# Two-layer graph attention network over 4096 nodes with dense adjacency

A Trainium2 kernel in raw Bass, and a series of changes to it. Each change is traced through the code, then its result is given.

Layer 0 runs over NC = 4 chunks of 1024 rows, and each chunk has U = 32 units, eight per head. A unit compares row scores in `s_rows` with column scores and leaves a byte mask in one of six slots of `ring`. DVE combines that mask with the adjacency bytes in `masks`, and PE multiplies it by weighted values split into three parts, accumulating in PSUM banks. Layer 1 repeats this in runs of 512 rows, and `Closing` normalises each run with square roots and a tanh supplied by ACT. A general path stands behind a flag for inputs outside the fast path's range. All order between engines comes from counted semaphores such as `unit_ready`, `unit_done`, `turned_out` and `s_in`, with `Chain` ordering dependent DVE steps.

## The inputs

The reference program's inputs, by name, type and shape:

~~~text
x: float32 [4096, 128]
adj: int32 [4096, 4096]
L0_gnn_W: float32 [128, 128]
L0_gnn_a: float32 [1, 4, 64]
L1_gnn_a: float32 [256, 1]
~~~

## The kernel

This version passes the check below. Parts that the changes do not touch are left out, as marked.

~~~python
import concourse.bass as bass
from concourse import mybir
from contextlib import ExitStack
F32, BF16, FP8, I32, U8, U16 = (mybir.dt.float32, mybir.dt.bfloat16, mybir.dt.float8e4, mybir.dt.int32, mybir.dt.uint8,
                                mybir.dt.uint16)
ALU = mybir.AluOpType
ACT = mybir.ActivationFunctionType
AXX = mybir.AxisListType.X
P = 128
SLOPE = 0.2
NEG_INF = 9.0e15
EPS = 1e-7
MAX_NORM = 1.0 - 0.001
LN_EPS = 1e-5
BANK = 512
PARTS = 3
TWO = 0x40
BOTH_SIGNS = float(0x8080)
ONE_TO_TWO = 8.0 / 7.0
LARGEST_SCORE = (40.0, 75.0)
LEAST_SCORE = (40.0, 100.0)
LARGEST_VARIANCE = 1e30
class Chain:
    def __init__(self, engine, semaphore):
        self.engine, self.semaphore, self.count = engine, semaphore, 0
    def post(self, instruction):
        self.count += 1
        instruction.then_inc(self.semaphore, 1)
        return self.count
    def need(self, count):
        self.engine.wait_ge(self.semaphore, count)
    def __call__(self, instruction):
        self.need(self.post(instruction))
def newton_root(step, root, square, scratch):
    e = step.engine
    step(e.tensor_scalar(root, root, 1e-30, None, ALU.max))
    step(e.reciprocal(scratch, root))
    step(e.tensor_tensor(scratch, scratch, square, ALU.mult))
    step(e.tensor_tensor(root, root, scratch, ALU.add))
    step(e.tensor_scalar(root, root, 0.5, None, ALU.mult))
def over(ap, tiles, width):
    return ap.rearrange("p (t o) -> p t o", o=1).broadcast_to([P, tiles, width])
def two_layer_gat(nc, x, adj, W, a0, a1, out):
    N, F = x.shape
    H, D = a0.shape[1], a0.shape[2] // 2
    T = N // P
    PAIRS = N // (2 * P)
# ... lines 48 to 50 left out
    def paired(ap):
        return ap.rearrange("p (q r) f -> p q (r f)", r=2)
    CT = 8
    C = CT * P
    NC = T // CT
    JU = 4
    UH = T // JU
    U = H * UH
    NB = CT // 2
    SLOTS, ABOVE_SLOTS = 6, 2
    K0 = D + 1
    K1 = F + 1
    W0 = 2 * PARTS * K0
    ON_ACT = [who == "A" for who in
              "VAVAAVAA" "AVAVAAVA" "AVAVAAVA" "AVAVAAVA"
              "AVAAVAAA" "AVAAVAAA" "AVAAVAAA" "AVAAVAAA"
              "AVAAVAAA" "AVAAVAAA" "AVAAVAAA" "AVAAVAAA"
              "AVAAVAAA" "AVAAVAAA" "AVAAVAAA" "AAAAVAAA"]
    DIRECT = [how == "D" for how in
              "DDDDDDDD" "DD-D----" "DD-D----" "DD-D----"
              "DD------" "DD------" "DD------" "DD------"
              "DD------" "DD------" "DD------" "DD------"
              "DD-DD-D-" "DD-DD-D-" "DD-DD-D-" "DD-D-D--"]
    GQ = 8
    QT = PAIRS // GQ
    Q = CT * QT
    QUARTERS = 4
    AHEAD = 4
    LAG = 4
    TAKE_AT = 1
    PIECES_AT = [3, 4, 5, 6, 11, 13]
    def groups_at(c, u):
        first, last = (12, 27) if c == 0 else (6, 27)
        if not first <= u <= last or c + 1 == NC:
            return range(0)
        n, k = last - first + 1, u - first
        return range(k * Q // n, (k + 1) * Q // n)
    RT = 4
    R = RT * P
    NR = T // RT
    GT = 8
    NG = T // GT
    W1 = 2 * PARTS * K1
    CHECKS = 32
    CHECK = N * N // P // 4 // CHECKS
    EARLY = T - CT
    score_rows = nc.dram_tensor("score_rows", (2 * H, N), F32, kind="Internal").ap()
    score_rows1 = nc.dram_tensor("score_rows1", (1, N), F32, kind="Internal").ap()
    general_rows1 = nc.dram_tensor("general_rows1", (1, N), F32, kind="Internal").ap()
    values_kept = nc.dram_tensor("values_kept", (P, T, F), F32, kind="Internal").ap()
    masks_kept = nc.dram_tensor("masks_kept", (NC, P, PAIRS, C // 2), I32, kind="Internal").ap()
    ctx = ExitStack()
    with ctx:
        def sb(name, shape, dt=F32, where=ctx):
            return where.enter_context(nc.sbuf_tensor(name, shape, dt))
        def sem(name):
            return ctx.enter_context(nc.semaphore(name))
        def sems(*names):
            return [sem(n) for n in names]
        ident = sb("ident", [P, P])
# ... lines 111 to 116 left out
        bank = [ctx.enter_context(nc.psum_tensor(f"bank{i}", [P, BANK], F32)) for i in range(8)]
# ... lines 118 to 155 left out
        def operand1(g, k, side):
            if g == 0:
                return late_operands[:, k, side * PARTS * K1:(side + 1) * PARTS * K1]
            if g == NG - 1:
                return last_operands[:, k, side * PARTS * K1:(side + 1) * PARTS * K1]
            return moving[:, PARTS * k:PARTS * (k + 1), 2 * (g - 1) + side, 0:K1]
        def three(ap):
            return ap if len(ap.shape) == 3 else ap.rearrange("p (q k) -> p q k", q=PARTS)
        def moving_part(g, side, q):
            if g == 0:
                return late_operands[:, :, (side * PARTS + q) * K1:(side * PARTS + q + 1) * K1]
            if g == NG - 1:
                return last_operands[:, :, (side * PARTS + q) * K1:(side * PARTS + q + 1) * K1]
            return moving[:, 0:PARTS * GT, 2 * (g - 1) + side, 0:K1].rearrange("p (t q) k -> p t q k", q=PARTS)[:, :, q, :]
# ... lines 170 to 176 left out
        def of_ring(*shape):
            size = 1
            for n in shape:
                size *= n
            lo = taken_at[0]
            taken_at[0] = lo + size
            assert taken_at[0] <= (SLOTS + ABOVE_SLOTS) * JU * C // 4
            return ring_f[:, lo:lo + size]
# ... lines 185 to 200 left out
        CB = len(check_in)
        s_rows1 = s_rows[:, 0, :].rearrange("p (y i) -> p y i", y=2)
        sides_of_run = [[masks[:, y, b * T * R:(b + 1) * T * R] for b in range(2)] for y in range(2)]
        def j_tile(half, k):
            return half.rearrange("p (q i r) -> p q i r", i=C, r=2)[:, k // 2, :, k % 2]
        def j_tile1(half, j):
            return half.rearrange("p (q i r) -> p q i r", i=R, r=2)[:, j // 2, :, j % 2]
        XPARTS = 4
        x_in = sems(*(f"x_in{k}" for k in range(XPARTS)))
        small_in, ident_zero, ident_ready, ones_ready, ident_b_ready = sems(
            "small_in", "ident_zero", "ident_ready", "ones_ready", "ident_b_ready")
        a_spread, dve_steps, proj_ready, weights_ready, transposed, T_copied, projected, taken = sems(
            "a_spread", "dve_steps", "proj_ready", "weights_ready", "transposed", "T_copied", "projected", "taken")
        s_spread, s_first, scores_turned, scores_copied, exp_given, scores_out, values_out = sems(
            "s_spread", "s_first", "scores_turned", "scores_copied", "exp_given", "scores_out", "values_out")
        cast_asked, cast_given, side_done, a1_taken, turned, turned_out, kept = sems(
            "cast_asked", "cast_given", "side_done", "a1_taken", "turned", "turned_out", "kept")
        quarter_in = sems("quarter_in0", "quarter_in1")
        adj_in = sems(*(f"adj_in{k}" for k in range(AHEAD)))
        s_in = sems("s_head_in0", "s_head_in1")
        s_read_act, s_read_dve = sems("s_read_act", "s_read_dve")
        signs_ready, compared, below_ready, unit_ready, unit_done, acc_ready, acc_taken = sems(
            "signs_ready", "compared", "below_ready", "unit_ready", "unit_done", "acc_ready", "acc_taken")
        elu_asked, elu_given = sems("elu_asked", "elu_given")
        roots_asked, roots_given, logs_asked, logs_given, scores1_ready, factors_asked, exp1_given, scores1_out = sems(
            "roots_asked", "roots_given", "logs_asked", "logs_given", "scores1_ready", "factors_asked", "exp1_given",
            "scores1_out")
        cast1_asked, cast1_given, moving1_ready = sems("cast1_asked", "cast1_given", "moving1_ready")
        mask_in = sems("mask_in0", "mask_in1")
        s_run_in = sems("s_run_in0", "s_run_in1")
        signs1_ready, below1_ready, group_ready, tile_ready, pair_taken = sems(
            "signs1_ready", "below1_ready", "group_ready", "tile_ready", "pair_taken")
        check_loaded = sems(*(f"check_loaded{n}" for n in range(CB)))
        check_done, odd_ready, odd_in, flag_ready = sems("check_done", "odd_ready", "odd_in", "flag_ready")
        turn_bank = [bank[4 + i] for i in range(4)]
        class Closing:
            def __init__(self, name, work, result, small, stats, mean_var, inv_std):
                self.work, self.result, self.small, self.stats, self.mean_var = work, result, small, stats, mean_var
                self.inv_std = inv_std
                self.asked, self.given, self.ready = sems(f"{name}_asked", f"{name}_given", f"{name}_ready")
                self.stored = sems(f"{name}_stored0", f"{name}_stored1")
                self.turns, self.answers, self.stores = 0, 0, [0, 0]
            def dve(self, step, v, e, lo=0, hi=RT):
                dve, y, tiles = step.engine, e % 2, hi - lo
                raw2, raw, scratch, norm, gain, big, root = (self.small[:, k, lo:hi] for k in range(7))
                work, result = self.work[:, lo:hi, :], self.result[:, y, lo:hi, :]
                before = self.turns
                self.turns += 3
                step(dve.tensor_tensor(work, v, v, ALU.mult))
                step(dve.reduce_sum(raw2, work, axis=AXX))
                dve.tensor_copy(norm, raw2).then_inc(self.asked, 1)
                dve.wait_ge(self.given, before + 1)
                newton_root(step, raw, raw2, scratch)
                step(dve.tensor_scalar(norm, raw, EPS, None, ALU.max))
                dve.tensor_copy(scratch, norm).then_inc(self.asked, 1)
                if e >= 2:
                    dve.wait_ge(self.stored[y], 16 * (e // 2))
                inv = self.inv_std[:, e * RT + lo:e * RT + hi]
                last = dve.tensor_tensor(result, feat[:, e * RT + lo:e * RT + hi, :], over(inv, tiles, F), ALU.mult)
                result_at = step.post(last)
                dve.wait_ge(self.given, before + 2)
                step(dve.reciprocal(scratch, norm))
                step(dve.tensor_tensor(gain, gain, scratch, ALU.mult))
                step(dve.tensor_tensor(norm, gain, raw, ALU.mult))
                step(dve.tensor_scalar(norm, norm, EPS, None, ALU.max))
                step(dve.tensor_scalar(big, norm, MAX_NORM, None, ALU.is_gt))
                step(dve.reciprocal(scratch, norm))
                step(dve.tensor_scalar(scratch, scratch, MAX_NORM, -1.0, ALU.mult, ALU.add))
                step(dve.tensor_tensor(scratch, scratch, big, ALU.mult))
                step(dve.tensor_scalar(scratch, scratch, 1.0, None, ALU.add))
                step(dve.tensor_tensor(gain, gain, scratch, ALU.mult))
                step(dve.tensor_tensor(work, v, over(gain, tiles, F), ALU.mult))
                step.need(result_at)
                step(dve.tensor_tensor(result, result, work, ALU.add))
# ... lines 275 to 279 left out
                step(last)
                dve.tensor_scalar(raw2, self.mean_var[:, lo:hi, 1], LN_EPS, None, ALU.add).then_inc(self.asked, 1)
                dve.wait_ge(self.given, before + 3)
                newton_root(step, root, raw2, scratch)
                step(dve.reciprocal(root, root))
# ... lines 285 to 288 left out
            def act(self, act, lo=0, hi=RT):
                raw2, raw, scratch, norm, gain, big, root = (self.small[:, k, lo:hi] for k in range(7))
                for to, frm, func in ((raw, norm, ACT.Sqrt), (gain, scratch, ACT.Tanh), (root, raw2, ACT.Sqrt)):
                    self.answers += 1
                    act.wait_ge(self.asked, self.answers)
                    act.activation(to, frm, func).then_inc(self.given, 1)
            def store(self, sp, e, lo=0, hi=RT):
                self.stores[e % 2] += 1
                sp.wait_ge(self.ready, sum(self.stores))
                sp.dma_start(out_rows[:, (e * RT + lo) // 2:(e * RT + hi) // 2, :], paired(self.result[:, e % 2, lo:hi, :]))\
                    .then_inc(self.stored[e % 2], 16)
            def all_stored(self, sp):
                for y in range(2):
                    sp.wait_ge(self.stored[y], 16 * self.stores[y])
        def roots_ask(step, rows, lo, hi, asked):
            dve = step.engine
            step(dve.tensor_scalar(rows[:, 0, lo:hi], var[:, lo:hi], LN_EPS, None, ALU.add))
            dve.tensor_scalar(rows[:, 1, lo:hi], var[:, lo:hi], float(F), None, ALU.mult).then_inc(asked, 1)
        def logs_ask(step, rows, inv_std, lo, hi, asked):
            dve = step.engine
            newton_root(step, rows[:, 2:4, lo:hi], rows[:, 0:2, lo:hi], rows[:, 4:6, lo:hi])
# ... lines 310 to 314 left out
            dve.tensor_scalar(plus, norm, 1.0, None, ALU.add)
            dve.tensor_scalar(minus, norm, -1.0, 1.0, ALU.mult, ALU.add).then_inc(asked, 1)
            step(dve.reciprocal(scratch, norm))
            step(dve.tensor_tensor(square, norm, norm, ALU.mult))
# ... lines 319 to 323 left out
        def gains(step, rows, inv_std, lo, hi, d1, s1, ready):
# ... lines 325 to 335 left out
            dve.tensor_tensor(s1[:, lo:hi], dots[:, 0, lo:hi], ratio, ALU.mult).then_inc(ready, 1)
        def hidden_sum(step, source, work, c):
            dve = step.engine
            flat = lambda ap: ap.rearrange("p t f -> p (t f)")
            mine = feat[:, c * CT:(c + 1) * CT, :]
            step(dve.scalar_tensor_tensor(out=flat(work), in0=flat(work), scalar=1.0, in1=flat(mine),
                                          op0=ALU.min, op1=ALU.add))
            return step.post(dve.scalar_tensor_tensor(out=flat(work), in0=flat(source), scalar=0.0, in1=flat(work),
                                                      op0=ALU.max, op1=ALU.add))
        def moments(step, work, stats):
            for t in range(CT):
                last = step.engine.bn_stats(stats[:, t, 0:6], work[:, t, :])
            return step.post(last)
        def centre(step, work, stats, mean_var, c):
            dve = step.engine
            for t in range(CT):
                last = dve.bn_aggr(mean_var[:, t, :], stats[:, t, 0:6])
            step(last)
            dve.tensor_copy(var[:, c * CT:(c + 1) * CT], mean_var[:, :, 1])
            return step.post(dve.tensor_tensor(feat[:, c * CT:(c + 1) * CT, :], work,
                                               mean_var[:, :, 0:1].broadcast_to([P, CT, F]), ALU.subtract))
        def dot(step, work, c, k):
            dve = step.engine
            a = a1_spread[:, k:k + 1, :].broadcast_to([P, CT, F])
            step(dve.tensor_tensor(work, feat[:, c * CT:(c + 1) * CT, :], a, ALU.mult))
            return step.post(dve.reduce_sum(dots[:, k, c * CT:(c + 1) * CT], work, axis=AXX))
        fast_closing = Closing("close", inv_std=inv_std, **fast_close)
        def load_quarter(pool, k):
            for q in range(NB):
                pool.dma_start(quarter[:, k % 2, :].rearrange("p (q r n) -> p q r n", r=2, n=C)[:, q, :, :],
                               adj_blocks[:, q, :, k * C:(k + 1) * C]).then_inc(quarter_in[k % 2], 16)
        def load_adj(pool, c, t):
            pool.dma_start(adj_tiles[:, t % AHEAD, :], adj_blocks[:, c * (CT // 2) + t // 2, t % 2, :])\
                .then_inc(adj_in[t % AHEAD], 16)
        def turn_quarter(pe, k):
            pe.wait_ge(quarter_in[k % 2], 16 * NB * (k // 2 + 1))
            src = quarter[:, k % 2, :].rearrange("p (t n) -> p t n", n=C).bitcast(BF16)
            for m in range(CT // 2):
# ... lines 374 to 377 left out
                for b in range(4):
                    for r in range(2):
                        last = pe.transpose(dst[:, (2 * b + r) * P:(2 * b + r + 1) * P],
                                            src[:, 2 * m + r, b * P:(b + 1) * P], ident_b[:, :])
                last.then_inc(turned, 1)
        def take_quarter(act, k, some=range(CT // 2)):
            for m in some:
                n = k * (CT // 2) + m
                act.wait_ge(turned, n + 1)
                dst = masks[:, 0, :].bitcast(U16).rearrange("p (j i) -> p j i", i=C)
                act.activation(dst[:, 4 * k:4 * k + 4, 2 * m * P:(2 * m + 2) * P],
                               turn_bank[n % 4][:, :].bitcast(U16).rearrange("p (j i) -> p j i", i=2 * P),
                               ACT.Copy, bias=BOTH_SIGNS, scale=ONE_TO_TWO).then_inc(turned_out, 1)
        def turn_group(pe, c, q):
            t = q // QT
            if q % QT == 0:
                pe.wait_ge(adj_in[t % AHEAD], 16 * ((c - 1) * (CT // AHEAD) + t // AHEAD + 1))
            pe.wait_ge(turned_out, c * Q + (q - 3))
            dst = turn_bank[q % 4][:, :].bitcast(BF16)
            src = adj_tiles[:, t % AHEAD, :].bitcast(BF16)
            for k in range(GQ):
                j = (q % QT) * GQ + k
                last = pe.transpose(dst[:, k * P:(k + 1) * P], src[:, j * P:(j + 1) * P], ident_b[:, :])
            last.then_inc(turned, 1)
        def take_group(act, c, q):
            t, j = q // QT, (q % QT) * GQ
            act.wait_ge(turned, c * Q + (q + 1))
            dst = masks[:, c % 2, :].bitcast(U16).rearrange("p (j i) -> p j i", i=C)
            act.activation(dst[:, j:j + GQ, t * P:(t + 1) * P],
                           turn_bank[q % 4][:, :].bitcast(U16).rearrange("p (j i) -> p j i", i=P),
                           ACT.Copy, bias=BOTH_SIGNS, scale=ONE_TO_TWO).then_inc(turned_out, 1)
        def weigh_values(dve, h):
            for b in range(2):
                dve.wait_ge(exp_given, b + 1)
                if h > 0:
                    dve.wait_ge(side_done, 2 * h)
                weight = (above_d, below_d)[b][:, h, :].rearrange("p (t o) -> p t o", o=1)
                dve.tensor_tensor(parts0[b][:, :, 0:D], values[:, :, h * D:(h + 1) * D],
                                  weight.broadcast_to([P, T, D]), ALU.mult)
                dve.tensor_copy(parts0[b][:, :, D:K0], weight).then_inc(cast_asked, 1)
        def take_high(dve, h):
            for b in range(2):
                dve.wait_ge(cast_given, 4 * h + b + 1)
                dve.tensor_tensor(parts0[b], parts0[b], all_columns[:, :, h, b, 0, :], ALU.subtract).then_inc(cast_asked, 1)
        def take_middle(dve, h):
            for b in range(2):
                dve.wait_ge(cast_given, 4 * h + 2 + b + 1)
                dve.tensor_tensor(all_columns[:, :, h, b, 2, :], parts0[b], all_columns[:, :, h, b, 1, :], ALU.subtract)\
                    .then_inc(side_done, 1)
        def round_part(act, h, q):
            for b in range(2):
                act.wait_ge(cast_asked, 4 * h + 2 * q + b + 1)
                act.activation(all_columns[:, :, h, b, q, :], parts0[b], ACT.Copy).then_inc(cast_given, 1)
        def act_count(c, u):
            return sum(ON_ACT[:c * U + u])
        def dve_count(c, u):
            return c * U + u - act_count(c, u)
        def below_slot(c, u):
            return ring[:, (c * U + u) % SLOTS, :]
        def above_count(c, u):
            return c * U + u - sum(DIRECT[:c * U + u])
        def above_slot(c, u):
            return ring[:, SLOTS + above_count(c, u) % ABOVE_SLOTS, :]
        by_above = [n for n in range(NC * U) if not DIRECT[n]]
        def wait_slot(engine, c, u):
            n = c * U + u - SLOTS
            if n >= 0:
                engine.wait_ge(unit_done, n + 1)
        def wait_above_slot(dve, c, u):
            n = above_count(c, u) - ABOVE_SLOTS
            if n >= 0:
                dve.wait_ge(unit_done, by_above[n] + 1)
        def wait_s(engine, c, u):
            h = u // UH
            if c == 0 and h < 2:
                engine.wait_ge(s_first, 2 * (h + 1))
            else:
                engine.wait_ge(s_in[h % 2], c * 32 + 16 * (h // 2))
        def act_unit(act, c, u):
# ... lines 457 to 467 left out
            if g == UH - 1:
                act.wait_ge(signs_ready, act_count(c, u + 1))
                act.sem_inc(s_read_act, 1)
        def dve_compare(dve, c, u):
            h, g = divmod(u, UH)
            wait_slot(dve, c, u)
            below = below_slot(c, u).bitcast(U8)
            for k in range(JU):
                j = g * JU + k
                last = dve.tensor_scalar(j_tile(below, k), s_rows[:, h % 2, :], neg_d[:, h, j:j + 1],
                                         float(TWO), ALU.is_lt, ALU.mult)
            last.then_inc(compared, 1)
        def dve_unit(dve, c, u):
            h, g = divmod(u, UH)
            if g == 0:
                wait_s(dve, c, u)
            compare_next = g + 1 < UH and not ON_ACT[c * U + u + 1]
            if compare_next and (c > 0 or h > 0):
                dve_compare(dve, c, u + 1)
            below = below_slot(c, u).bitcast(I32)
            m = masks[:, c % 2, :].bitcast(I32)[:, g * (JU * C // 4):(g + 1) * (JU * C // 4)]
            done = unit_ready if DIRECT[c * U + u] else below_ready
            if c == 0 and h == 0 and g % 2 == 0:
                dve.wait_ge(turned_out, (g // 2 + 1) * (Q // QUARTERS))
            elif c > 0 and u == 0:
                dve.wait_ge(turned_out, (c + 1) * Q)
            if ON_ACT[c * U + u]:
                dve.wait_ge(signs_ready, act_count(c, u + 1))
                dve.scalar_tensor_tensor(out=below, in0=below, scalar=1, in1=m, op0=ALU.logical_shift_right,
                                         op1=ALU.bitwise_and).then_inc(done, 1)
            else:
                dve.wait_ge(compared, dve_count(c, u + 1))
                dve.tensor_tensor(below, below, m, ALU.bitwise_and).then_inc(done, 1)
                if all(ON_ACT[c * U + u + 1:c * U + (h + 1) * UH]):
                    dve.sem_inc(s_read_dve, 1)
            if not DIRECT[c * U + u]:
                dve.wait_ge(below_ready, above_count(c, u + 1))
                wait_above_slot(dve, c, u)
                dve.tensor_tensor(above_slot(c, u).bitcast(I32), m, below, ALU.bitwise_xor).then_inc(unit_ready, 1)
            if compare_next and c == 0 and h == 0:
                dve_compare(dve, c, u + 1)
        def pe_unit(pe, c, u):
            h, g = divmod(u, UH)
            if c == 0 and g == 0:
                pe.wait_ge(side_done, 2 * (h + 1))
            pe.wait_ge(unit_ready, c * U + (u + 1))
# ... lines 514 to 538 left out
        def take_head(step, c, h):
            dve = step.engine
            for b in range(NB):
                dve.wait_ge(acc_ready, c * (H * NB) + (h * NB + b + 1))
                parts = bank[b][:, 0:2 * W0].rearrange("p (m q k) -> p m k q", q=PARTS, k=K0)
                dve.tensor_reduce(evac[:, 2 * b:2 * b + 2, :, :].rearrange("p t b k -> p (t b) k"), parts, axis=AXX,
                                  op=ALU.add).then_inc(acc_taken, 1)
            dve.wait_ge(acc_taken, c * (H * NB) + (h + 1) * NB)
            mine = slice(c * CT, (c + 1) * CT)
# ... lines 548 to 557 left out
        def elu_exp(act, c):
            act.wait_ge(elu_asked, c + 1)
            act.activation(work, attended, ACT.Exp).then_inc(elu_given, 1)
        def weigh_group(dve, g):
            sides = early_sides if g < 2 else late_sides
# ... lines 563 to 569 left out
        def take_high1(dve, g):
            sides = early_sides if g < 2 else late_sides
            for b in range(2):
                dve.wait_ge(cast1_given, 4 * g + b + 1)
                dve.tensor_tensor(sides[b], sides[b], moving_part(g, b, 0), ALU.subtract).then_inc(cast1_asked, 1)
        def take_middle1(dve, g):
            sides = early_sides if g < 2 else late_sides
            for b in range(2):
                dve.wait_ge(cast1_given, 4 * g + 2 + b + 1)
                dve.tensor_tensor(moving_part(g, b, 2), sides[b], moving_part(g, b, 1), ALU.subtract)\
                    .then_inc(moving1_ready, 1)
        def round_part1(act, g, q):
            sides = early_sides if g < 2 else late_sides
            for b in range(2):
                act.wait_ge(cast1_asked, 4 * g + 2 * q + b + 1)
                act.activation(moving_part(g, b, q), sides[b], ACT.Copy).then_inc(cast1_given, 1)
# ... lines 586 to 598 left out
        def split_group(dve, e, g):
# ... lines 600 to 607 left out
            dve.scalar_tensor_tensor(out=mine, in0=mine, scalar=1, in1=here, op0=ALU.logical_shift_right,
                                     op1=ALU.bitwise_and).then_inc(below1_ready, 1)
            dve.wait_ge(below1_ready, e * NG + (g + 1))
            dve.tensor_tensor(words(above, g * GT, GT), words(above, g * GT, GT), words(below, g * GT, GT),
                              ALU.bitwise_xor).then_inc(group_ready, 1)
        def evacuate_run(dve, e, lo=0, hi=RT):
            for t in range(lo, hi):
                dve.wait_ge(tile_ready, e * RT + (t + 1))
                for side in range(2):
                    parts = bank[2 * t + side][:, 0:PARTS * K1].rearrange("p (q k) -> p k q", q=PARTS)
                    last = dve.tensor_reduce(evac1[:, t, side, :], parts, axis=AXX, op=ALU.add)
                last.then_inc(pair_taken, 1)
        def finish_run(step, e, lo=0, hi=RT):
            dve = step.engine
            dve.wait_ge(pair_taken, e * RT + hi)
            mine = slice(e * RT + lo, e * RT + hi)
            dve.wait_ge(exp1_given, 4 if e < EARLY // RT else 8)
            flat = evac1[:, lo:hi, :, :].rearrange("p t b k -> p (t b) k")
            step(dve.tensor_tensor(flat, flat, over(factors1[:, mine, :].rearrange("p t b -> p (t b)"), 2 * (hi - lo), K1),
# ... lines 627 to 632 left out
        def check_part(dve, k):
            dve.wait_ge(check_loaded[k % CB], 16 * (k // CB + 1))
            dve.wait_ge(check_done, k + 1)
            dve.tensor_tensor(seen, seen, check_in[k % CB], ALU.bitwise_or).then_inc(check_done, 1)
        def begin_checks(dve):
            dve.memset(seen, 0)
            dve.memset(low_bits.bitcast(U8), 0x3F).then_inc(check_done, 1)
        def late_scores(sp, n):
            lo, hi = (0, EARLY) if n == 0 else (EARLY, T)
            sp.wait_ge(scores1_ready, n + 1)
            sp.dma_start(score_rows1[0:1, lo * P:hi * P].rearrange("o (t p) -> p (o t)", p=P), s1[:, lo:hi],
                         allow_slow_non_contiguous=True)\
                .then_inc(scores1_out, 16)
        def load_masks(sp, e):
            per = C // R
            words = slice((e % per) * R // 2, (e % per + 1) * R // 2)
            sp.dma_start(sides_of_run[e % 2][0].bitcast(I32).rearrange("p (q i) -> p q i", i=R // 2),
                         masks_kept[e // per, :, :, words]).then_inc(mask_in[e % 2], 16)
        kept_flat = masks_kept.rearrange("c p q i -> c p (q i)")
        def load_s1(sp, e):
            sp.dma_start(s_rows1[:, e % 2, :], score_rows1[0:1, e * R:(e + 1) * R].broadcast_to([P, R]))\
                .then_inc(s_run_in[e % 2], 16)
        def late_exp(act, n):
            lo, hi = (0, EARLY) if n == 0 else (EARLY, T)
            act.wait_ge(scores1_ready, n + 1)
            act.activation(above_d1[:, lo:hi], d1[:, lo:hi], ACT.Exp).then_inc(exp1_given, 1)
            act.activation(below_d1[:, lo:hi], d1[:, lo:hi], ACT.Exp, scale=SLOPE).then_inc(exp1_given, 1)
            act.wait_ge(factors_asked, n + 1)
            act.activation(factors1[:, lo:hi, 0], rows[:, 0, lo:hi], ACT.Exp, scale=1.0 - SLOPE).then_inc(exp1_given, 1)
            act.activation(factors1[:, lo:hi, 1], rows[:, 1, lo:hi], ACT.Exp, scale=SLOPE - 1.0).then_inc(exp1_given, 1)
        def raise_flag(step):
# ... lines 664 to 690 left out
            step(dve.tensor_reduce(odd[0:1, 0:1], odd_row[0:1, :], axis=AXX, op=ALU.max))
            dve.tensor_scalar(flag[0:1, 0:1], odd[0:1, 0:1], 1.0, None, ALU.is_gt).then_inc(flag_ready, 1)
            dve.wait_ge(flag_ready, 1)
        fast.close()
# ... lines 695 to 716 left out
        B = N // BANK
        def one(ap):
            return ap.rearrange("p a b -> p (a b)")
        def by_parity(ap):
            return ap[:, :].rearrange("p (q k r) -> p q r k", k=P, r=2)
        def in_tiles(ap):
            return ap[:, :].rearrange("p (q r k) -> p q r k", k=P, r=2)
        class General:
            def __init__(self, layer, heads, width, s_of):
                self.heads, self.width, self.s_of = heads, width, s_of
                self.loaded, self.adj_in, self.adj_used, self.chain, self.masked, self.expd = sems(
                    *(f"g_{n}{layer}" for n in ("loaded", "adj_in", "adj_used", "chain", "masked", "expd")))
                self.turned, self.turned_out, self.sums, self.normed, self.given = sems(
                    *(f"g_{n}{layer}" for n in ("turned", "turned_out", "sums", "normed", "given")))
# ... lines 731 to 741 left out
            def wait_loaded(self, engine):
                engine.wait_ge(self.loaded, 32 if self.heads > 1 else 16)
            def dve(self, dve):
                heads, width = self.heads, self.width
                dve.memset(rowwise[:, 3:4], 0.0).then_inc(self.adj_used, 1)
                self.wait_loaded(dve)
                with dve.Fori(0, PAIRS) as iq:
                    for r in range(2):
                        it = iq * 2 + r
                        dve.wait_ge(self.adj_in, it * 16 + 16)
                        dve.tensor_scalar(in_tiles(keep), by_parity(adj_tile), 0.0, None, ALU.is_gt).then_inc(self.chain, 1)
                        dve.tensor_scalar(in_tiles(away), by_parity(adj_tile), 0.0, -NEG_INF, ALU.is_le, ALU.mult)\
                            .then_inc(self.adj_used, 1)
                        for h in range(heads):
# ... lines 756 to 761 left out
                            dve.scalar_tensor_tensor(out=e_rows[:, :], in0=e_rows[:, :], scalar=SLOPE, in1=e_rows[:, :],
                                                     op0=ALU.mult, op1=ALU.max).then_inc(self.chain, 1)
                            dve.wait_ge(self.chain, c + 2)
                            dve.tensor_tensor(e_rows[:, :], e_rows[:, :], keep[:, :], ALU.mult).then_inc(self.chain, 1)
                            dve.wait_ge(self.chain, c + 3)
                            dve.wait_ge(self.adj_used, it + 2)
                            dve.tensor_tensor(e_rows[:, :], e_rows[:, :], away[:, :], ALU.add).then_inc(self.chain, 1)
                            dve.wait_ge(self.chain, c + 4)
                            dve.reduce_max(rowwise[:, 0:1], e_rows[:, :], axis=AXX).then_inc(self.chain, 1)
                            dve.wait_ge(self.chain, c + 5)
                            dve.tensor_scalar(rowwise[:, 1:2], rowwise[:, 0:1], -1.0, None, ALU.mult).then_inc(self.masked, 1)
                            dve.wait_ge(self.expd, q + 1)
                            dve.reciprocal(rowwise[:, 3:4], rowwise[:, 2:3]).then_inc(self.normed, 1)
                            for n in range(B):
                                dve.wait_ge(self.turned, q * B + (n + 1))
                                dve.tensor_copy(eT[:, n % 2, :], bank[n % 2][:, :]).then_inc(self.turned_out, 1)
                            dve.wait_ge(self.sums, q + 1)
                            dve.wait_ge(self.normed, q + 1)
                            dve.tensor_scalar(one(summed[:, bass.ds(it, 1), h * width:(h + 1) * width]),
                                              bank[2][:, 0:width], rowwise[:, 3:4], None, ALU.mult).then_inc(self.given, 1)
                dve.wait_ge(self.given, T * heads)
            def act(self, act):
                with act.Fori(0, T) as it:
                    for h in range(self.heads):
                        act.wait_ge(self.masked, it * self.heads + (h + 1))
                        act.activation(e_rows[:, :], e_rows[:, :], ACT.Exp, bias=rowwise[:, 1:2],
                                       accum_out=rowwise[:, 2:3]).then_inc(self.expd, 1)
            def pe(self, pe):
                heads, width = self.heads, self.width
                self.wait_loaded(pe)
                with pe.Fori(0, T) as it:
                    for h in range(heads):
                        q = it * heads + h
                        pe.wait_ge(self.expd, q + 1)
                        def turn(n):
                            for k in range(4):
                                j = 4 * n + k
                                last = pe.transpose(bank[n % 2][:, k * P:(k + 1) * P], e_rows[:, j * P:(j + 1) * P],
                                                    ident[:, :])
                            last.then_inc(self.turned, 1)
                        turn(0)
                        for n in range(B):
# ... lines 804 to 818 left out
        def flagged(engine):
            return engine.If(engine.value_load(flag[0:1, 0:1], min_val=0, max_val=1) > 0)
# ... lines 821 to 831 left out
        def general_vector(dve):
# ... lines 833 to 835 left out
            for c in range(NC):
                source = summed[:, c * CT:(c + 1) * CT, :]
                dve.tensor_scalar(g_work, source, 0.0, None, ALU.min).then_inc(g_elu_asked, 1)
                dve.wait_ge(g_elu_given, c + 1)
                step.need(hidden_sum(step, source, g_work, c))
# ... lines 841 to 868 left out
        def general_tensor(pe):
            general0.pe(pe)
            pe.wait_ge(hidden_done, 1)
            general1.pe(pe)
        with nc.Block() as block:
            @block.sync
            def _(sp):
# ... lines 876 to 883 left out
                sp.dma_start(score_rows.rearrange("k (t p) -> t k p", p=P), turned_scores).then_inc(scores_out, 16)
                sp.wait_ge(taken, T // 2)
                sp.dma_start(values_kept, values).then_inc(values_out, 16)
                sp.wait_ge(scores_out, 16)
                def keep(c):
                    sp.wait_ge(turned_out, (c + 1) * Q)
                    sp.dma_start(masks_kept[c].rearrange("p q i -> p (q i)"), masks[:, c % 2, :].bitcast(I32))\
                        .then_inc(kept, 16)
                def load_s(c, h):
                    before = c * H + h - 1
                    sp.wait_ge(s_read_act, before)
                    sp.wait_ge(s_read_dve, before)
                    sp.dma_start(s_rows[:, h % 2, :], score_rows[H + h:H + h + 1, c * C:(c + 1) * C].broadcast_to([P, C]))\
                        .then_inc(s_in[h % 2], 16)
                for c in range(NC):
                    if c > 0:
                        load_s(c, 1)
                    keep(c)
                    load_s(c, 2)
                    load_s(c, 3)
                    if c + 1 < NC:
                        load_s(c + 1, 0)
                sp.wait_ge(kept, 16 * NC)
                sp.wait_ge(unit_done, (NC - 1) * U)
                load_masks(sp, 0)
                late_scores(sp, 0)
                sp.wait_ge(scores1_out, 16)
                sp.wait_ge(s_read_act, (NC - 1) * H + 3)
                sp.wait_ge(s_read_dve, (NC - 1) * H + 3)
                load_s1(sp, 0)
                load_s1(sp, 1)
                sp.wait_ge(unit_done, NC * U)
                load_masks(sp, 1)
                late_scores(sp, 1)
                sp.wait_ge(scores1_out, 32)
                for e in range(2, NR):
                    sp.wait_ge(tile_ready, RT * (e - 1))
                    load_masks(sp, e)
                    load_s1(sp, e)
                    fast_closing.store(sp, e - 2)
                fast_closing.store(sp, NR - 2)
                sp.wait_ge(odd_ready, 1)
# ... lines 926 to 934 left out
            def _(pool):
                pool.memset(ones, 1.0).then_inc(ones_ready, 1)
                pool.memset(ident[:, :], 0.0).then_inc(ident_zero, 1)
                pool.wait_ge(ident_zero, 1)
                pool.affine_select(out=ident[:, :], in_=ident[:, :], compare_op=ALU.not_equal, fill=1.0, base=0,
                                   pattern=[[-1, P]], channel_multiplier=1).then_inc(ident_ready, 1)
                pool.wait_ge(ident_ready, 1)
                pool.tensor_copy(ident_b[:, :], ident[:, :]).then_inc(ident_b_ready, 1)
                pool.wait_ge(x_in[XPARTS - 2], 16)
                load_quarter(pool, 0)
                pool.wait_ge(x_in[XPARTS - 1], 16)
                load_quarter(pool, 1)
                for k in range(2, QUARTERS):
                    pool.wait_ge(turned, (k - 1) * (Q // QUARTERS))
                    load_quarter(pool, k)
                for c in range(1, NC):
                    for t in range(CT):
                        if c == 1 and t < AHEAD:
                            pool.wait_ge(turned, (QUARTERS - 1 + t // 2) * (Q // QUARTERS))
                        else:
                            pool.wait_ge(turned, c * Q + (t - AHEAD + 1) * QT)
                        load_adj(pool, c, t)
                pool.wait_ge(unit_done, NC * U)
                for k in range(CHECKS):
                    if k >= CB:
                        pool.wait_ge(check_done, k - CB + 2)
                    if k == 0:
                        pool.wait_ge(kept, 16 * NC)
                        pool.wait_ge(factors_asked, 2)
                    pool.dma_start(check_in[k % CB], kept_flat[k // (CHECKS // NC), :, (k % (CHECKS // NC)) * CHECK:
                                                               (k % (CHECKS // NC) + 1) * CHECK]).then_inc(check_loaded[k % CB], 16)
            @block.tensor
            def _(pe):
                pe.wait_ge(small_in, 48)
# ... lines 969 to 973 left out
                def turn_x(n):
                    if n % (T // 4 // XPARTS) == 0:
                        pe.wait_ge(x_in[n // (T // 4 // XPARTS)], 16)
                    if n >= 2:
                        pe.wait_ge(T_copied, n - 1)
                    for t in range(4 * n, 4 * n + 4):
                        last = pe.transpose(bank[n % 2][:, (t % 4) * P:(t % 4 + 1) * P], feat[:, t, :], ident[:, :])
                    last.then_inc(transposed, 1)
# ... lines 982 to 1161 left out
            def _(dve):
# ... lines 1163 to 1168 left out
                dve.reduce_sum(proj[:, F:F + H], wa[:, 1, :, :], axis=AXX)
                dve.reduce_sum(proj[:, F + H:F + 2 * H], wa[:, 0, :, :], axis=AXX).then_inc(proj_ready, 1)
                dve.tensor_copy(a1_spread[:, :, :].rearrange("p k f -> p (k f)"), bank[3][:, 0:2 * F])\
                    .then_inc(a1_taken, 1)
# ... lines 1173 to 1314 left out
_INS = ['x', 'adj', 'L0_gnn_W', 'L0_gnn_a', 'L1_gnn_a']
_OUTS = [((4096, 128), 'float32')]
def kernel(**inputs):
# ... lines 1318 to 1323 left out
    for name in _INS:
        a = _np.ascontiguousarray(inputs[name])
        arrays[f"in_{name}_dram"] = a
        args.append(nc.dram_tensor(f"in_{name}_dram", a.shape, _mybir.dt.from_np(a.dtype), kind="ExternalInput").ap())
    for i, (shape, dtype) in enumerate(_OUTS):
        dt = _mybir.dt.from_np(_np.dtype(dtype))
        args.append(nc.dram_tensor(f"out_{i}_dram", shape, dt, kind="ExternalOutput").ap())
# ... lines 1331 to 1334 left out
~~~

## The check

Each version is built for the chip and then run in the instruction-level simulator with its race detector on. The run must end, and the outputs must be finite and agree with the reference within bounds. A version can fail by a data race (a PSUM bank conflict among them), a semaphore race, a deadlock, NaN or inf, wrong values, a read of memory that it has not written, or a refusal by the build. The simulator fills memory that was never written with NaN and refuses most reads of bytes that still belong to an earlier tile.

## Change 1, to the kernel above

This one passes the check and is taken as given; a later change starts from it.

~~~diff
--- before.py
+++ after.py
@@ -218,7 +218,7 @@
         quarter_in = sems("quarter_in0", "quarter_in1")
         adj_in = sems(*(f"adj_in{k}" for k in range(AHEAD)))
         s_in = sems("s_head_in0", "s_head_in1")
-        s_read_act, s_read_dve = sems("s_read_act", "s_read_dve")
+        s_read_act, s_read_dve, s_read_pool, pool_compared = sems("s_read_act", "s_read_dve", "s_read_pool", "pool_compared")
         signs_ready, compared, below_ready, unit_ready, unit_done, acc_ready, acc_taken = sems(
             "signs_ready", "compared", "below_ready", "unit_ready", "unit_done", "acc_ready", "acc_taken")
         elu_asked, elu_given = sems("elu_asked", "elu_given")
~~~

## Change 2, on top of change 1

This one passes the check and is taken as given; some later changes start from it.

~~~diff
--- before.py
+++ after.py
@@ -17,6 +17,7 @@
 TWO = 0x40
 BOTH_SIGNS = float(0x8080)
 ONE_TO_TWO = 8.0 / 7.0
+FAR = -1e20
 LARGEST_SCORE = (40.0, 75.0)
 LEAST_SCORE = (40.0, 100.0)
 LARGEST_VARIANCE = 1e30
@@ -61,16 +62,16 @@
     K0 = D + 1
     K1 = F + 1
     W0 = 2 * PARTS * K0
-    ON_ACT = [who == "A" for who in
-              "VAVAAVAA" "AVAVAAVA" "AVAVAAVA" "AVAVAAVA"
-              "AVAAVAAA" "AVAAVAAA" "AVAAVAAA" "AVAAVAAA"
-              "AVAAVAAA" "AVAAVAAA" "AVAAVAAA" "AVAAVAAA"
-              "AVAAVAAA" "AVAAVAAA" "AVAAVAAA" "AAAAVAAA"]
+    COMPARES = ("VAVAAVAA" "AVAVAAVA" "AVAVAAVA" "AVAVAAVA"
+                "PAPAPAPA" "PAPAPAPA" "PAPAPAPA" "PAPAPAPA"
+                "PAPAPAPA" "PAPAPAPA" "PAPAPAPA" "PAPAPAPA"
+                "PAPAPAPA" "PAPAPAPA" "PAPAPAPA" "PAPAPAPA")
+    ON_ACT, ON_DVE, ON_POOL = ([who == one for who in COMPARES] for one in "AVP")
     DIRECT = [how == "D" for how in
               "DDDDDDDD" "DD-D----" "DD-D----" "DD-D----"
-              "DD------" "DD------" "DD------" "DD------"
-              "DD------" "DD------" "DD------" "DD------"
-              "DD-DD-D-" "DD-DD-D-" "DD-DD-D-" "DD-D-D--"]
+              "D-------" "D-------" "D-------" "D-------"
+              "D-------" "D-------" "D-------" "D-------"
+              "DD-D----" "DD-D----" "DD-D----" "DD-D----"]
     GQ = 8
     QT = PAIRS // GQ
     Q = CT * QT
@@ -431,7 +432,9 @@
         def act_count(c, u):
             return sum(ON_ACT[:c * U + u])
         def dve_count(c, u):
-            return c * U + u - act_count(c, u)
+            return sum(ON_DVE[:c * U + u])
+        def pool_count(c, u):
+            return sum(ON_POOL[:c * U + u])
         def below_slot(c, u):
             return ring[:, (c * U + u) % SLOTS, :]
         def above_count(c, u):
@@ -477,11 +480,27 @@
                 last = dve.tensor_scalar(j_tile(below, k), s_rows[:, h % 2, :], neg_d[:, h, j:j + 1],
                                          float(TWO), ALU.is_lt, ALU.mult)
             last.then_inc(compared, 1)
+        def pool_unit(pool, c, u):
+            h, g = divmod(u, UH)
+            if g == 0:
+                wait_s(pool, c, u)
+            if ON_POOL[c * U + u]:
+                wait_slot(pool, c, u)
+                below = below_slot(c, u).bitcast(U8)
+                for k in range(JU):
+                    last = pool.tensor_scalar(j_tile(below, k), s_rows[:, h % 2, :], scores[:, g * JU + k, h:h + 1],
+                                              FAR, ALU.add, ALU.mult)
+                last.then_inc(pool_compared, 1)
+            if g == UH - 1:
+                pool.wait_ge(pool_compared, pool_count(c, u + 1))
+                pool.sem_inc(s_read_pool, 1)
         def dve_unit(dve, c, u):
             h, g = divmod(u, UH)
             if g == 0:
                 wait_s(dve, c, u)
-            compare_next = g + 1 < UH and not ON_ACT[c * U + u + 1]
+                if not any(ON_DVE[c * U + u:c * U + (h + 1) * UH]):
+                    dve.sem_inc(s_read_dve, 1)
+            compare_next = g + 1 < UH and ON_DVE[c * U + u + 1]
             if compare_next and (c > 0 or h > 0):
                 dve_compare(dve, c, u + 1)
             below = below_slot(c, u).bitcast(I32)
@@ -495,10 +514,14 @@
                 dve.wait_ge(signs_ready, act_count(c, u + 1))
                 dve.scalar_tensor_tensor(out=below, in0=below, scalar=1, in1=m, op0=ALU.logical_shift_right,
                                          op1=ALU.bitwise_and).then_inc(done, 1)
+            elif ON_POOL[c * U + u]:
+                dve.wait_ge(pool_compared, pool_count(c, u + 1))
+                dve.scalar_tensor_tensor(out=below, in0=below, scalar=TWO * 0x01010101, in1=m, op0=ALU.bitwise_and,
+                                         op1=ALU.bitwise_and).then_inc(done, 1)
             else:
                 dve.wait_ge(compared, dve_count(c, u + 1))
                 dve.tensor_tensor(below, below, m, ALU.bitwise_and).then_inc(done, 1)
-                if all(ON_ACT[c * U + u + 1:c * U + (h + 1) * UH]):
+                if not any(ON_DVE[c * U + u + 1:c * U + (h + 1) * UH]):
                     dve.sem_inc(s_read_dve, 1)
             if not DIRECT[c * U + u]:
                 dve.wait_ge(below_ready, above_count(c, u + 1))
@@ -893,6 +916,8 @@
                     before = c * H + h - 1
                     sp.wait_ge(s_read_act, before)
                     sp.wait_ge(s_read_dve, before)
+                    if before > H:
+                        sp.wait_ge(s_read_pool, before - H)
                     sp.dma_start(s_rows[:, h % 2, :], score_rows[H + h:H + h + 1, c * C:(c + 1) * C].broadcast_to([P, C]))\
                         .then_inc(s_in[h % 2], 16)
                 for c in range(NC):
@@ -910,6 +935,7 @@
                 sp.wait_ge(scores1_out, 16)
                 sp.wait_ge(s_read_act, (NC - 1) * H + 3)
                 sp.wait_ge(s_read_dve, (NC - 1) * H + 3)
+                sp.wait_ge(s_read_pool, (NC - 2) * H + 3)
                 load_s1(sp, 0)
                 load_s1(sp, 1)
                 sp.wait_ge(unit_done, NC * U)
@@ -947,13 +973,25 @@
                 for k in range(2, QUARTERS):
                     pool.wait_ge(turned, (k - 1) * (Q // QUARTERS))
                     load_quarter(pool, k)
+                def load_next(c, t):
+                    if c == 1 and t < AHEAD:
+                        pool.wait_ge(turned, (QUARTERS - 1 + t // 2) * (Q // QUARTERS))
+                    else:
+                        pool.wait_ge(turned, c * Q + (t - AHEAD + 1) * QT)
+                    load_adj(pool, c, t)
+                for t in range(CT):
+                    load_next(1, t)
+                for t in range(AHEAD):
+                    load_next(2, t)
                 for c in range(1, NC):
-                    for t in range(CT):
-                        if c == 1 and t < AHEAD:
-                            pool.wait_ge(turned, (QUARTERS - 1 + t // 2) * (Q // QUARTERS))
-                        else:
-                            pool.wait_ge(turned, c * Q + (t - AHEAD + 1) * QT)
-                        load_adj(pool, c, t)
+                    for u in range(U):
+                        pool_unit(pool, c, u)
+                        for q in groups_at(c, u):
+                            t = q // QT
+                            if q % QT == QT - 1 and t + AHEAD < CT:
+                                load_next(c + 1, t + AHEAD)
+                            elif q % QT == QT - 1 and c + 2 < NC:
+                                load_next(c + 2, t + AHEAD - CT)
                 pool.wait_ge(unit_done, NC * U)
                 for k in range(CHECKS):
                     if k >= CB:
~~~

## Change 3, to the kernel above

~~~diff
--- before.py
+++ after.py
@@ -247,19 +247,19 @@
                 before = self.turns
                 self.turns += 3
                 step(dve.tensor_tensor(work, v, v, ALU.mult))
-                step(dve.reduce_sum(raw2, work, axis=AXX))
-                dve.tensor_copy(norm, raw2).then_inc(self.asked, 1)
+                dve.reduce_sum(raw2, work, axis=AXX).then_inc(self.asked, 1)
+                dve.wait_ge(self.asked, before + 1)
                 dve.wait_ge(self.given, before + 1)
                 newton_root(step, raw, raw2, scratch)
-                step(dve.tensor_scalar(norm, raw, EPS, None, ALU.max))
-                dve.tensor_copy(scratch, norm).then_inc(self.asked, 1)
+                dve.tensor_scalar(norm, raw, EPS, None, ALU.max).then_inc(self.asked, 1)
                 if e >= 2:
                     dve.wait_ge(self.stored[y], 16 * (e // 2))
                 inv = self.inv_std[:, e * RT + lo:e * RT + hi]
                 last = dve.tensor_tensor(result, feat[:, e * RT + lo:e * RT + hi, :], over(inv, tiles, F), ALU.mult)
                 result_at = step.post(last)
+                dve.wait_ge(self.asked, before + 2)
+                step(dve.reciprocal(scratch, norm))
                 dve.wait_ge(self.given, before + 2)
-                step(dve.reciprocal(scratch, norm))
                 step(dve.tensor_tensor(gain, gain, scratch, ALU.mult))
                 step(dve.tensor_tensor(norm, gain, raw, ALU.mult))
                 step(dve.tensor_scalar(norm, norm, EPS, None, ALU.max))
~~~

The change drops two copies from `Closing.dve`, posts `asked` from the instructions producing `raw2` and `norm`, and moves the reciprocal into `scratch` ahead of the second `given` wait. Two things are to be checked: whether `norm` and `scratch`, as `Closing.act` reads them, hold the values meant for its `Sqrt` and `Tanh` at each `asked` count, and whether `scratch` is never written while `Closing.act` may read it.

`Closing.act` is untouched. At its first `asked` count it runs `Sqrt` from `norm`, at the second `Tanh` from `scratch`, at the third `Sqrt` from `raw2`. The diff posts the first count from `reduce_sum(raw2, ...)` without copying `raw2` into `norm`, so the first `Sqrt` reads whatever `norm` held before. It posts the second from the instruction that writes `norm`, so `Tanh` is offered what `newton_root` left in `scratch`. Both operands are wrong.

After that second post, DVE issues the `result` product, waits for `asked` at `before + 2`, and issues `step(dve.reciprocal(scratch, norm))`. That wait shows only that DVE's own `norm` is complete. ACT's `Tanh` waits for the same count of the same semaphore. The wait that marks the end of `Tanh`, `given` at `before + 2`, now stands after the reciprocal.

One increment therefore releases both the write of `scratch` and the read of it, on two engines with nothing between them. The stale operands are a fault of values; the race stands whatever they hold, and is met when the first call reaches its second request.

Verdict: it fails with a data race.

Result: the version failed with a data race.

~~~text
RaceCondition: Single-core race (core 0)
READ(ring) without proper synchronization with prior op WRITE(ring) which is DVE instruction #783, but this READ is only synchronized with DVE instructions through #781.
Prior Instruction I-14863 : DVE Reciprocal wait:S[close_asked]>=2 out=[dt.float32@ring_set+5672:[[8192, 128], [1, 4]]] in=[dt.float32@ring_set+5676:[[8192, 128], [1, 4]]]  update:S[dve_steps]++1
Current Instruction I-13021 : ACT Activation wait:S[close_asked]>=2 out=[dt.float32@ring_set+5680:[[8192, 128], [1, 4]]] in=[dt.float32@ring_set+5672:[[8192, 128], [1, 4]], 0, 1, 0] func=ActivationFunctionType.Tanh  update:S[close_given]++1
~~~

## Change 4, on top of change 2

~~~diff
--- before.py
+++ after.py
@@ -916,8 +916,6 @@
                     before = c * H + h - 1
                     sp.wait_ge(s_read_act, before)
                     sp.wait_ge(s_read_dve, before)
-                    if before > H:
-                        sp.wait_ge(s_read_pool, before - H)
                     sp.dma_start(s_rows[:, h % 2, :], score_rows[H + h:H + h + 1, c * C:(c + 1) * C].broadcast_to([P, C]))\
                         .then_inc(s_in[h % 2], 16)
                 for c in range(NC):
~~~

The change removes the wait on `s_read_pool` that precedes each refill of `s_rows` in `load_s` once `before` exceeds `H`, and keeps the later one before `load_s1`. Two things are to be checked: whether the waits on `s_read_act` and `s_read_dve` order every `pool_unit` read of `s_rows[:, h % 2, :]` before `load_s` refills that half, and whether the remaining `s_read_pool` wait covers Pool's last reads before `load_s1`.

From `c` = 1, Pool reads `s_rows[:, h % 2, :]` for units 0, 2, 4 and 6 of each head. `load_s(1, 2)` overwrites half 0, which head 0 of that chunk reads, once `s_read_act` and `s_read_dve` reach `before` = 5. DVE compares nothing in that head, so `dve_unit` makes its fifth increment at `g == 0`, ahead of its wait on `pool_compared`. ACT makes its fifth at `g == UH - 1`, after `signs_ready` reaches `act_count`, which leaves Pool's units out.

Slot reuse through `wait_slot` reaches only six units back: u = 7 needs `unit_done` at 34, covering u = 0 and 1. Pool's unit 6 needs 33, so its four reads of half 0 can still be running when SP issues the refill. The DMA's write of `s_rows` races with them.

The kept wait asks for (4 - 2) * 4 + 3 = 11. Pool posts once per head from `c` = 1, so 11 means head 2 of `c` = 3, the last reader of half 0. `s_rows1` lies in `s_rows[:, 0, :]`, so `load_s1` is covered, but that wait stands behind every `load_s`.

Verdict: it fails with a data race.

Result: the version failed with a data race.

~~~text
RaceCondition: Single-core race (core 0)
WRITE(s_rows) without proper synchronization with prior op READ(s_rows) which is Pool instruction #53, but this WRITE is only synchronized with Pool instructions through #41. The current op is SDMA packets on HWDGE queue of SP (qSPDynamicHW) engines 0,1,2,3,4,5,6,7,8,9,10,11,12,13,14,15 (#15 on engine 0).
Prior Instruction I-333 :  PL TensorScalarPtr out=[dt.uint8@ring_set+10241:[[32768, 128], [2, 1024]]] in=[dt.float32@s_rows_set:[[2048, 128], [1, 1024]], dt.float32@scores_set+216:[[256, 128], [1, 1]], -100000000000000000000] op0=AluOpType.add reverse0=False op1=AluOpType.mult reverse1=False apply_transpose=False is_tensor_scalar_addr=False is_scalar_tensor_tensor=False is_tensor_tensor_scan=False negate_second_output=False  update:S[pool_compared]++1
[cut]
~~~

## Change 5, on top of change 2

~~~diff
--- before.py
+++ after.py
@@ -513,10 +513,6 @@
             if ON_ACT[c * U + u]:
                 dve.wait_ge(signs_ready, act_count(c, u + 1))
                 dve.scalar_tensor_tensor(out=below, in0=below, scalar=1, in1=m, op0=ALU.logical_shift_right,
-                                         op1=ALU.bitwise_and).then_inc(done, 1)
-            elif ON_POOL[c * U + u]:
-                dve.wait_ge(pool_compared, pool_count(c, u + 1))
-                dve.scalar_tensor_tensor(out=below, in0=below, scalar=TWO * 0x01010101, in1=m, op0=ALU.bitwise_and,
                                          op1=ALU.bitwise_and).then_inc(done, 1)
             else:
                 dve.wait_ge(compared, dve_count(c, u + 1))
~~~

The change deletes the `ON_POOL` branch of `dve_unit`, so units compared by Pool take the `else` branch, which waits on `compared` and ANDs `below` with `m`. Two things are to be checked: whether the wait on `compared` orders that AND after Pool's writes to `below_slot`, and whether the AND with `m` alone leaves in `below` no set bit but `TWO`.

The `else` branch waits for `compared` at `dve_count(c, u + 1)`, which sums `ON_DVE`. `COMPARES` has three V in each of the four strings of `c` = 0 and none later, so from `c` = 1 every such wait asks for 12, a count already reached in `c` = 0. Pool posts `pool_compared`, and DVE no longer waits on it.

The first Pool unit is `c` = 1, `u` = 0, number 32, in slot 32 % 6 = 2 of `ring`. Pool writes it with four `tensor_scalar` instructions after `wait_s` and `unit_done` at 27. DVE's AND on the same slot follows `wait_s`, `turned_out` at 32 and the stale 12. None of these follows Pool's writes, so the AND can read the slot before or during them, and it posts `unit_ready` regardless.

The bytes hold a second fault. `FAR` drives Pool's byte for a negative sum to 0xFF, and `masks` holds 0x80 or 0xC0, so the AND keeps the sign bit beside `TWO`. That yields wrong numbers only once PE uses the slot; the unordered access happens earlier, at the AND itself.

Verdict: it fails with a data race.

Result: the version failed with a data race.

~~~text
RaceCondition: Single-core race (core 0)
READ(ring) without proper synchronization with prior op WRITE(ring) which is Pool instruction #38, but this READ is only synchronized with Pool instructions through #9.
Prior Instruction I-325 :  PL TensorScalarPtr wait:S[unit_done]>=27 out=[dt.uint8@ring_set+8192:[[32768, 128], [2, 1024]]] in=[dt.float32@s_rows_set:[[2048, 128], [1, 1024]], dt.float32@scores_set:[[256, 128], [1, 1]], -100000000000000000000] op0=AluOpType.add reverse0=False op1=AluOpType.mult reverse1=False apply_transpose=False is_tensor_scalar_addr=False is_scalar_tensor_tensor=False is_tensor_tensor_scan=False negate_second_output=False 
[cut]
~~~
